# Semaphore bookkeeping rewritten: the helper class becomes a factory function with ring sizes as keywords, and the expert stage keeps one set instead of two

A Trainium2 kernel in raw Bass, reviewed for correctness before it was run.

## The reference

~~~python
import numpy as np
import jax
import jax.numpy as jnp
def _softmax(x, axis=-1):
    return jax.nn.softmax(x, axis=axis)
def _gelu(x):
    return jax.nn.gelu(x, approximate=True)
def _silu(x):
    return jax.nn.silu(x)
def _sigmoid(x):
    return jax.nn.sigmoid(x)
def _layernorm(x, axis=-1, eps=1e-05):
    m = jnp.mean(x, axis=axis, keepdims=True)
    v = jnp.var(x, axis=axis, keepdims=True)
    return (x - m) / jnp.sqrt(v + eps)
def _scatter_add(tgt, idx, src, axis=0):
    return tgt.at[idx].add(src)
def _segment_sum(src, seg, n):
    return jax.ops.segment_sum(src, seg, n)
kernel_name = 'mk_hybrid_d1_jaxref_r4_9bca28'
def setup_inputs(seed: int=0):
    np.random.seed(seed)
    _w = jnp.asarray
    def _L0_attn_a_setup():
        import jax, jax.numpy as jnp
        import numpy as np
        H = 16
        G = 4
        MAX_POS = 128
        key = jax.random.key(seed)
        ks = jax.random.split(key, 6)
        B, T, D = (8, 256, 256)
        hd = D // H
        s = 0.02
        return {'x': jax.random.normal(ks[0], (B, T, D), jnp.float32), 'Wq': jax.random.normal(ks[1], (D, D), jnp.float32) * s, 'Wk': jax.random.normal(ks[2], (hd * G, D), jnp.float32) * s, 'Wv': jax.random.normal(ks[3], (hd * G, D), jnp.float32) * s, 'Wo': jax.random.normal(ks[4], (D, D), jnp.float32) * s, 'E': jax.random.normal(ks[5], (2 * MAX_POS - 1, hd), jnp.float32) * s}
    _L0_attn_a_in = _L0_attn_a_setup()
    def _L0_attn_b_setup():
        import math
        import jax, jax.numpy as jnp
        import numpy as np
        EMBED_DIM = 256
        NUM_HEADS = 16
        HEAD_DIM = EMBED_DIM // NUM_HEADS
        def _xavier(key, fan_in, fan_out):
            lim = math.sqrt(6.0 / (fan_in + fan_out))
            return jax.random.uniform(key, (fan_out, fan_in), jnp.float32, -lim, lim)
        key = jax.random.key(seed)
        kx, kq, kk, kv, ko = jax.random.split(key, 5)
        B, L = (4, 512)
        x = jax.random.normal(kx, (B, L, EMBED_DIM), jnp.float32)
        return {'x': x, 'wq': _xavier(kq, EMBED_DIM, EMBED_DIM), 'bq': jnp.zeros((EMBED_DIM,), jnp.float32), 'wk': _xavier(kk, EMBED_DIM, EMBED_DIM), 'bk': jnp.zeros((EMBED_DIM,), jnp.float32), 'wv': _xavier(kv, EMBED_DIM, EMBED_DIM), 'bv': jnp.zeros((EMBED_DIM,), jnp.float32), 'wo': _xavier(ko, EMBED_DIM, EMBED_DIM), 'bo': jnp.zeros((EMBED_DIM,), jnp.float32)}
    _L0_attn_b_in = _L0_attn_b_setup()
    def _L0_ffn_setup():
        import math
        import jax, jax.numpy as jnp
        import numpy as np
        CAPACITY_FACTOR = 1.25
        key = jax.random.key(seed)
        ks = jax.random.split(key, 5)
        B, S, H, F, E = (4, 1024, 256, 256, 32)
        scale_in = 1.0 / math.sqrt(H)
        scale_mid = 1.0 / math.sqrt(F)
        return {'x': jax.random.normal(ks[0], (B, S, H), dtype=jnp.float32), 'w_router': jax.random.normal(ks[1], (H, E), dtype=jnp.float32) * scale_in, 'w_gate': jax.random.normal(ks[2], (E, H, F), dtype=jnp.float32) * scale_in, 'w_up': jax.random.normal(ks[3], (E, H, F), dtype=jnp.float32) * scale_in, 'w_down': jax.random.normal(ks[4], (E, F, H), dtype=jnp.float32) * scale_mid}
    _L0_ffn_in = _L0_ffn_setup()
    _d = {'L0_attn_a_x': _L0_attn_a_in['x'], 'L0_attn_a_Wq': _L0_attn_a_in['Wq'], 'L0_attn_a_Wk': _L0_attn_a_in['Wk'], 'L0_attn_a_Wv': _L0_attn_a_in['Wv'], 'L0_attn_a_Wo': _L0_attn_a_in['Wo'], 'L0_attn_a_E': _L0_attn_a_in['E'], 'L0_attn_b_wq': _L0_attn_b_in['wq'], 'L0_attn_b_bq': _L0_attn_b_in['bq'], 'L0_attn_b_wk': _L0_attn_b_in['wk'], 'L0_attn_b_bk': _L0_attn_b_in['bk'], 'L0_attn_b_wv': _L0_attn_b_in['wv'], 'L0_attn_b_bv': _L0_attn_b_in['bv'], 'L0_attn_b_wo': _L0_attn_b_in['wo'], 'L0_attn_b_bo': _L0_attn_b_in['bo'], 'L0_ffn_w_router': _L0_ffn_in['w_router'], 'L0_ffn_w_gate': _L0_ffn_in['w_gate'], 'L0_ffn_w_up': _L0_ffn_in['w_up'], 'L0_ffn_w_down': _L0_ffn_in['w_down']}
    _x0 = _d['L0_attn_a_x']
    _d['L0_attn_a_x'] = jax.random.normal(jax.random.fold_in(jax.random.key(seed), 1), (8, 1024, 256), dtype=_x0.dtype)
    del _x0
    return _d
def reference(L0_attn_a_x, L0_attn_a_Wq, L0_attn_a_Wk, L0_attn_a_Wv, L0_attn_a_Wo, L0_attn_a_E, L0_attn_b_wq, L0_attn_b_bq, L0_attn_b_wk, L0_attn_b_bk, L0_attn_b_wv, L0_attn_b_bv, L0_attn_b_wo, L0_attn_b_bo, L0_ffn_w_router, L0_ffn_w_gate, L0_ffn_w_up, L0_ffn_w_down):
    def _L0_attn_a_ref(x, Wq, Wk, Wv, Wo, E):
        import jax, jax.numpy as jnp
        import numpy as np
        H = 16
        G = 4
        MAX_POS = 128
        B, T, D = x.shape
        hd = D // H
        r = H // G
        q = (x @ Wq.T).reshape(B, T, H, hd).transpose(0, 2, 1, 3)
        k = (x @ Wk.T).reshape(B, T, G, hd)
        v = (x @ Wv.T).reshape(B, T, G, hd)
        k = jnp.repeat(k, r, axis=2).transpose(0, 2, 1, 3)
        v = jnp.repeat(v, r, axis=2).transpose(0, 2, 1, 3)
        q = q * (1.0 / hd) ** 0.5
        scores = jnp.einsum('bhqd,bhkd->bhqk', q, k)
        pos = jnp.arange(T)
        dist = jnp.clip(pos[None, :] - pos[:, None], -MAX_POS + 1, MAX_POS - 1) + MAX_POS - 1
        R = E[dist]
        bias = jnp.einsum('bhqd,kqd->bhqk', q, R)
        scores = scores + bias
        attn = jax.nn.softmax(scores, axis=-1)
        out = jnp.einsum('bhqk,bhkd->bhqd', attn, v)
        out = out.transpose(0, 2, 1, 3).reshape(B, T, D)
        return out @ Wo.T
    def _L0_attn_b_ref(x, wq, bq, wk, bk, wv, bv, wo, bo):
        import math
        import jax, jax.numpy as jnp
        import numpy as np
        EMBED_DIM = 256
        NUM_HEADS = 16
        HEAD_DIM = EMBED_DIM // NUM_HEADS
        def _xavier(key, fan_in, fan_out):
            lim = math.sqrt(6.0 / (fan_in + fan_out))
            return jax.random.uniform(key, (fan_out, fan_in), jnp.float32, -lim, lim)
        B, L, D = x.shape
        H, Dh = (NUM_HEADS, HEAD_DIM)
        def proj(w, b):
            return (jnp.einsum('bld,ed->ble', x, w) + b).reshape(B, L, H, Dh).transpose(0, 2, 1, 3)
        q, k, v = (proj(wq, bq), proj(wk, bk), proj(wv, bv))
        scale = 1.0 / math.sqrt(H)
        scores = jnp.einsum('bhqd,bhkd->bhqk', q, k) * scale
        attn = jax.nn.softmax(scores, axis=-1)
        out = jnp.einsum('bhqk,bhkd->bhqd', attn, v)
        out = out.transpose(0, 2, 1, 3).reshape(B, L, D)
        return jnp.einsum('bld,ed->ble', out, wo) + bo
    def _L0_ffn_ref(x, w_router, w_gate, w_up, w_down):
        import math
        import jax, jax.numpy as jnp
        import numpy as np
        CAPACITY_FACTOR = 1.25
        B, S, H = x.shape
        E = w_gate.shape[0]
        T = B * S
        C = int(math.ceil(CAPACITY_FACTOR * T / E))
        xt = x.reshape(T, H)
        logits = xt @ w_router
        probs = jax.nn.softmax(logits, axis=-1)
        top1 = jnp.argmax(probs, axis=-1)
        gate = jnp.take_along_axis(probs, top1[:, None], axis=1)[:, 0]
        onehot = jax.nn.one_hot(top1, E, dtype=jnp.int32)
        pos = jnp.cumsum(onehot, axis=0)[jnp.arange(T), top1] - 1
        accepted = pos < C
        slot = jnp.where(accepted, top1 * C + pos, E * C)
        buf = jnp.zeros((E * C + 1, H), dtype=x.dtype).at[slot].set(xt)
        buf = buf[:E * C].reshape(E, C, H)
        g = jnp.einsum('ech,ehf->ecf', buf, w_gate)
        u = jnp.einsum('ech,ehf->ecf', buf, w_up)
        y = jnp.einsum('ecf,efh->ech', jax.nn.silu(g) * u, w_down)
        out_tok = y.reshape(E * C, H)[jnp.clip(slot, 0, E * C - 1)]
        out_tok = jnp.where(accepted[:, None], out_tok * gate[:, None], 0.0)
        return (xt + out_tok).reshape(B, S, H)
    x = L0_attn_a_x
    x = x + _L0_attn_a_ref(_layernorm(x, axis=-1), L0_attn_a_Wq, L0_attn_a_Wk, L0_attn_a_Wv, L0_attn_a_Wo, L0_attn_a_E)
    x = x + _L0_ffn_ref(_layernorm(x, axis=-1), L0_ffn_w_router, L0_ffn_w_gate, L0_ffn_w_up, L0_ffn_w_down)
    x = x + _L0_attn_b_ref(_layernorm(x, axis=-1), L0_attn_b_wq, L0_attn_b_bq, L0_attn_b_wk, L0_attn_b_bk, L0_attn_b_wv, L0_attn_b_bv, L0_attn_b_wo, L0_attn_b_bo)
    x = x + _L0_ffn_ref(_layernorm(x, axis=-1), L0_ffn_w_router, L0_ffn_w_gate, L0_ffn_w_up, L0_ffn_w_down)
    return x
_drawn_inputs = setup_inputs
def setup_inputs(seed=0):
    import zlib
    import numpy as np
    out = dict(_drawn_inputs(seed))
    spreads = {'L0_attn_b_bq': (0.0, 2.0),
     'L0_attn_b_bk': (0.0, 2.0),
     'L0_attn_b_bv': (0.0, 0.443),
     'L0_attn_b_bo': (0.0, 0.435)}
    factors = {'L0_attn_a_Wq': 8.0,
     'L0_attn_a_Wk': 8.0,
     'L0_attn_a_Wv': 8.0,
     'L0_attn_a_Wo': 8.0,
     'L0_attn_a_E': 8.0,
     'L0_attn_b_wq': 3.224}
    for name, (base, spread) in spreads.items():
        noise = np.random.default_rng([zlib.crc32(name.encode()), seed]).standard_normal(out[name].shape)
        drawn = base * np.exp(spread * noise) if base else spread * noise
        out[name] = jnp.asarray(drawn.astype(out[name].dtype))
    for name, factor in factors.items():
        out[name] = (out[name] * factor).astype(out[name].dtype)
    return out
~~~

## The kernel before

This version passed the check below.

Parts that the change does not touch are left out, as marked.

~~~python
from contextlib import ExitStack
import concourse.bass as bass
from concourse import mybir
F32 = mybir.dt.float32
BF16 = mybir.dt.bfloat16
I32 = mybir.dt.int32
U32 = mybir.dt.uint32
ALU = mybir.AluOpType
ACT = mybir.ActivationFunctionType
AX = mybir.AxisListType
P = 128
B, T, D = 8, 1024, 256
N = B * T
NT = N // P
H, HD = 16, 16
G = 4
HG = H // G
MAX_POS = 128
NREL = 2 * MAX_POS - 1
EPS = 1e-5
E = 32
CAP = 320
CHUNK = 512
CT = CHUNK // P
KT = T // P
SPLITS = 6
KR = SPLITS * HD
KM = KR + 3
VW = 2 * HD
REL = NREL - 1 + P
RELROW = 512
UNITS = B * G * 2
HALF = T // 2
STEPS = 16
BODY = 4
MOVES = 8
class Sems:
    def __init__(self, nc, names):
        self._nc, self._stack, self._all = nc, ExitStack(), []
        for name in names.split():
            handle = self._stack.enter_context(nc.semaphore(name))
            self.__dict__[name] = handle
            self._all.append(handle)
    def ring(self, name, n):
        made = [self._stack.enter_context(self._nc.semaphore(f"{name}{k}")) for k in range(n)]
        self._all += made
        self.__dict__[name] = made
    def close(self):
        with self._nc.Block() as block:
            @block.sync
            def _(sp):
                for handle in self._all:
                    sp.sem_clear(handle)
        self._stack.close()
def wait(eng, sem, count):
    if not isinstance(count, int) or count > 0:
        eng.wait_ge(sem, count)
def wait_apart(eng, s, sem, count):
    wait(eng, sem, count)
    if not isinstance(count, int):
        eng.sem_inc(s.passed, 1)
def load_transposed(nc, kind, weights, ident):
    s = Sems(nc, "w_read w_turned w_copied")
    with ExitStack() as ctx:
        raws = [ctx.enter_context(nc.sbuf_tensor(f"{kind}_raw_{k}", [P, 2, D], F32)) for k in range(len(weights))]
        pt = ctx.enter_context(nc.psum_tensor(f"{kind}_w_pt", [P, 2, 4, P], F32))
        jobs = [(k, a) for k, (w, _, _) in enumerate(weights) for a in range(-(-w.shape[0] // P))]
        with nc.Block() as block:
            @block.sync
            def _(sp):
                for k, (w, _, _) in enumerate(weights):
                    rows = min(P, w.shape[0])
                    sp.dma_start(raws[k][0:rows, 0:w.shape[0] // rows, :],
                                 w.rearrange("(a p) d -> p a d", p=rows)).then_inc(s.w_read, 16)
            @block.tensor
            def _(pe):
                pe.wait_ge(s.w_read, 16 * len(weights))
                for n, (k, a) in enumerate(jobs):
                    rows = min(P, weights[k][0].shape[0])
                    wait(pe, s.w_copied, n - 1)
                    for half in range(2):
                        last = nc.tensor.transpose(pt[:, n % 2, half, 0:rows],
                                                   raws[k][0:rows, a, half * P:(half + 1) * P],
                                                   ident[0:rows, 0:rows])
                    last.then_inc(s.w_turned, 1)
            @block.vector
            def _(dve):
                for n, (k, a) in enumerate(jobs):
                    w, out, view = weights[k]
                    rows = min(P, w.shape[0])
                    dve.wait_ge(s.w_turned, n + 1)
                    for half in range(2):
                        dst, src = view(out[:, half, a * rows:(a + 1) * rows], pt[:, n % 2, half, 0:rows])
                        last = nc.vector.tensor_copy(dst, src)
                    last.then_inc(s.w_copied, 1)
    s.close()
def as_is(dst, src):
# ... lines 98 to 103 left out
def normalize_steps(nc, s, xc, stats, mv, rstd, xn, k):
    for t in range(CT):
        last = nc.vector.bn_stats(stats[:, t, :], xc[:, t, :])
    last.then_inc(s.stat, 1)
    wait_apart(nc.vector, s, s.stat, 2 * k + 1)
    for t in range(CT):
        last = nc.vector.bn_aggr(mv[:, t, :], stats[:, t, :])
    last.then_inc(s.stat, 1)
    nc.vector.wait_ge(s.stat, 2 * k + 2)
    nc.vector.tensor_scalar(rstd[:, 0, :], mv[:, :, 1], EPS, None, ALU.add).then_inc(s.var, 1)
    nc.vector.wait_ge(s.dev, k + 1)
    nc.vector.reciprocal(rstd[:, 2, :], rstd[:, 1, :]).then_inc(s.rec, 1)
    nc.vector.wait_ge(s.rec, k + 1)
    for t in range(CT):
        last = nc.vector.tensor_scalar(xn[:, t, :], xc[:, t, :], mv[:, t, 0:1], rstd[:, 2, t:t + 1],
                                       ALU.subtract, ALU.mult)
    last.then_inc(s.xn_ready, 1)
def project(nc, kind, x_dram, X, w, Q, K, V, ident):
    A = kind == "A"
    heads = G if A else H
    nv = heads * HD
    cols = V.shape[4]
    s = Sems(nc, "w_in bias_in stat var dev rec xn_ready turned xt_ready mm v_mm q1 qf r1 q2 q3"
                 " v_ready bias_row bias_mm bias_col ones passed")
    s.ring("x_in", 2)
    s.ring("parts_out", 4)
    s.ring("v_out", 2)
    with ExitStack() as ctx:
        def sb(name, shape, dt=F32):
            return ctx.enter_context(nc.sbuf_tensor(f"{kind}p_{name}", shape, dt))
        def psum(name, shape):
            return ctx.enter_context(nc.psum_tensor(f"{kind}p_{name}", shape, F32))
        nk = 64 if A else D
        wqT, wkT, wvT = sb("wqT", [P, 2, D]), sb("wkT", [P, 2, nk]), sb("wvT", [P, 2, nv])
        load_transposed(nc, kind, [(w["q"], wqT, by_width), (w["k"], wkT, by_half_width if A else by_width),
                             (w["v"], wvT, as_is)], ident)
        if A:
            tensors = [(0, P, 0.25, None), (1, P, 0.25, None), (2, nk, 1.0, 0), (2, nk, 1.0, 1)]
        else:
# ... lines 143 to 157 left out
        with nc.Block() as block:
            @block.sync
            def _(sp):
                if A:
                    sp.dma_start(brow[0:1, 0, 0:HD], w["E"][0:1, :]).then_inc(s.bias_in, 16)
                    sp.dma_start(brow[0:1, 1, 0:HD], w["E"][NREL - 1:NREL, :]).then_inc(s.bias_in, 16)
                else:
                    sp.dma_start(brow[0:1, 0, :], w["bq"].rearrange("(a n) -> a n", a=1)).then_inc(s.bias_in, 16)
                    sp.dma_start(brow[0:1, 1, :], w["bk"].rearrange("(a n) -> a n", a=1)).then_inc(s.bias_in, 16)
                    sp.dma_start(bv[:, :], w["bv"].rearrange("(a n) -> a n", a=1).broadcast_to([P, nv])).then_inc(s.w_in, 16)
# ... lines 168 to 193 left out
        M = len(tensors)
# ... lines 195 to 208 left out
        with nc.Block() as block:
# ... lines 210 to 289 left out
            def _(pool):
                def split(c, half, b):
                    for m, (prod, rows, scale, col) in enumerate(tensors):
                        pool.wait_ge(s.q1, M * c + (m + 1))
                        wait(pool, s.q3, M * c + (m + 1 - M))
                        nc.gpsimd.tensor_tensor(rest[0:rows, m, :], full[0:rows, m, :],
                                                part(m, rows, 0), ALU.subtract).then_inc(s.r1, 1)
                chunks(pool, [(0, split)])
            @block.tensor
            def _(pe):
                def turn(c, half, b):
                    pe.wait_ge(s.xn_ready, c + 1)
                    wait(pe, s.xt_ready, c)
                    for t in range(CT):
                        for d in range(2):
                            last = nc.tensor.transpose(pT[:, d, t * P:(t + 1) * P],
                                                       xn[:, half, t, d * P:(d + 1) * P], ident[:, :])
                    last.then_inc(s.turned, 1)
                def multiply(c, half, b):
                    pe.wait_ge(s.xt_ready, c + 1)
                    wait(pe, s.v_ready, c)
                    for t in range(CT):
                        for d in range(2):
                            last = nc.tensor.matmul(pV[:, t, :], xT[:, half, d, t * P:(t + 1) * P],
                                                    wvT[:, d, :], start=(d == 0), stop=(d == 1))
                    last.then_inc(s.v_mm, 1)
                    wait(pe, s.qf, M * c)
                    for k, (wT, at, rows) in enumerate(products):
                        for d in range(2):
                            last = nc.tensor.matmul(pR[k][0:rows, :], wT[:, d, at:at + rows],
                                                    xT[:, half, d, :], start=(d == 0), stop=(d == 1))
                        last.then_inc(s.mm, 1)
                chunks(pe, [(0, multiply), (1, turn)])
    s.close()
def relative_rows(nc, emb, rel, relrow, identF):
    s = Sems(nc, "e_in e_turned e_copied e_diff e_parts e_placed z_set z_out")
    with ExitStack() as ctx:
        raw = ctx.enter_context(nc.sbuf_tensor("e_raw", [P, 2, HD], F32))
        eT = ctx.enter_context(nc.sbuf_tensor("e_T", [HD, 2 * P], F32))
        diff = ctx.enter_context(nc.sbuf_tensor("e_diff", [HD, 2, REL], F32))
        parts = ctx.enter_context(nc.sbuf_tensor("e_parts", [HD, 3, REL], BF16))
        zeros = ctx.enter_context(nc.sbuf_tensor("e_zeros", [P, STEPS, RELROW], F32))
        pt = ctx.enter_context(nc.psum_tensor("e_pt", [P, 2, P], F32))
        with nc.Block() as block:
            @block.sync
            def _(sp):
                sp.dma_start(raw[:, 0, :], emb[0:P, :]).then_inc(s.e_in, 16)
                sp.dma_start(raw[0:NREL - P, 1, :], emb[P:NREL, :]).then_inc(s.e_in, 16)
                sp.wait_ge(s.z_set, 1)
                for r in range(relrow.shape[0]):
                    sp.dma_start(relrow[r].rearrange("q p c -> p q c"), zeros[:, :, :]).then_inc(s.z_out, 16)
                sp.wait_ge(s.e_parts, 3)
                at = 0
                for part, rows in ((2, 1), (1, 1), (0, 1), (1, 1), (0, 1), (0, 1)):
                    sp.dma_start(rel[at:at + HD, :], parts[:, part, :]).then_inc(s.e_placed, 16)
                    at += HD
                sp.wait_ge(s.e_placed, 16 * SPLITS)
                sp.wait_ge(s.z_out, 16 * relrow.shape[0])
            @block.gpsimd
            def _(pool):
                nc.gpsimd.memset(zeros[:, :, :], 0.0).then_inc(s.z_set, 1)
            @block.tensor
            def _(pe):
                pe.wait_ge(s.e_in, 32)
                nc.tensor.transpose(pt[0:HD, 0, :], raw[:, 0, :], identF[:, :])
                nc.tensor.transpose(pt[0:HD, 1, 0:NREL - P], raw[0:NREL - P, 1, :],
                                    identF[0:NREL - P, 0:NREL - P]).then_inc(s.e_turned, 1)
            @block.vector
            def _(dve):
                dve.wait_ge(s.e_turned, 1)
                nc.vector.tensor_copy(eT[:, 0:NREL], pt[0:HD, :, :].rearrange("p a b -> p (a b)")[:, 0:NREL]).then_inc(s.e_copied, 1)
                dve.wait_ge(s.e_copied, 1)
                nc.vector.tensor_scalar(diff[:, 0, 0:NREL - 1], eT[:, 1:NREL], eT[:, 0:1], None, ALU.subtract)
                nc.vector.tensor_scalar(diff[:, 0, NREL - 1:REL], eT[:, NREL - 1:NREL].broadcast_to([HD, P]),
                                        eT[:, 0:1], None, ALU.subtract).then_inc(s.e_diff, 1)
                dve.wait_ge(s.e_diff, 1)
                nc.vector.tensor_copy(parts[:, 0, :], diff[:, 0, :]).then_inc(s.e_parts, 1)
                dve.wait_ge(s.e_parts, 1)
                nc.vector.tensor_tensor(diff[:, 1, :], diff[:, 0, :], parts[:, 0, :], ALU.subtract).then_inc(s.e_diff, 1)
                dve.wait_ge(s.e_diff, 2)
                nc.vector.tensor_copy(parts[:, 1, :], diff[:, 1, :]).then_inc(s.e_parts, 1)
                dve.wait_ge(s.e_parts, 2)
                nc.vector.tensor_tensor(parts[:, 2, :], diff[:, 1, :], parts[:, 1, :], ALU.subtract).then_inc(s.e_parts, 1)
    s.close()
AHEAD_MAX = 24
AHEAD_REL = 34
AHEAD_REL_STORE = 32
AHEAD_REL_LOAD = 27
def attend(nc, kind, Q, K, V, OD, emb, RR, MD, identF, identB):
    A = kind == "A"
    names = "max_full max_free kept nm_ready ms_a ms_ready mt_full mt_copied md_out st_full probs pv_done ot_copied passed"
    s = Sems(nc, names + (" rel_full rel_copied band_ready" if A else ""))
    s.ring("qs_in", BODY)
    s.ring("m_in", BODY)
    s.ring("ks_in", 2)
    s.ring("v_in", 2)
    s.ring("od_out", 2)
    if A:
        s.ring("rel_out", 8)
        s.ring("bias_in", 4)
    NV = 1 if A else HG
    KV = 2
    with ExitStack() as ctx:
        def sb(name, shape, dt=F32):
            return ctx.enter_context(nc.sbuf_tensor(f"{kind}a_{name}", shape, dt))
        def psum(name, shape):
            return ctx.enter_context(nc.psum_tensor(f"{kind}a_{name}", shape, F32))
        qs = sb("qs", [KM, BODY, HG, HALF], BF16)
        ks = sb("ks", [KM, 2, KV if A else HG, T], BF16)
        vals = sb("vals", [P, 2, KT, NV, VW])
        probs = sb("probs", [P, 4, 2, HALF])
        osb = sb("osb", [P, 2, HALF])
        NPART = 3 if A else 2
# ... lines 403 to 442 left out
        with nc.Block() as block:
# ... lines 444 to 690 left out
            def _(act):
                def copy_relative(i, kk):
# ... lines 693 to 695 left out
                    if kk % 2 == 0:
                        wait(act, s.rel_out[(pair - 2) % 8], 16 * (4 * i + (pair - 2) // 8 + 1))
                    nc.scalar.copy(relsb[:, pair % 2, kk % 2, :], pX[:, 0:REL]).then_inc(s.rel_copied, 1)
                def copy_max(i, kk):
                    u, slot, _ = unit_of(i, kk)
# ... lines 701 to 708 left out
                def copy_out(i, kk):
                    u, slot, _ = unit_of(i, kk)
                    act.wait_ge(s.pv_done, KT * (u + 1))
                    wait(act, s.od_out[slot % 2], 16 * (2 * i + (kk // STEPS) // 2))
                    nc.scalar.copy(osb[:, slot % 2, :], pO[:, :]).then_inc(s.ot_copied, 1)
                steps(act, ([(AHEAD_REL, 1, 0, copy_relative)] if A else [])
# ... lines 715 to 719 left out
            for lag, step in stages:
                k = j + lag
                if not isinstance(i, int) or 0 <= n * i + k < 2 * B:
                    step(n * i + k, k % n, k % 2, (n // 2) * i + k // 2, i + k // n)
    body(-1)
    body(0)
    with eng.Fori(1, 2 * B // n - 1) as i:
        body(i)
    body(2 * B // n - 1)
def after_attention(nc, kind, x_dram, X, XN, LG, OD, w, identF):
    A = kind == "A"
    BN = 4
    s = Sems(nc, "w_in w_zero w_spread w_turned w_copied ones d_in bounded inverted divided wo_mm added stat var dev rec xn_ready passed"
                 " turned xt_ready routed kept logits summed")
    s.ring("o_in", BN)
    s.ring("x_in", 2)
    with ExitStack() as ctx:
        def sb(name, shape, dt=F32):
            return ctx.enter_context(nc.sbuf_tensor(f"{kind}o_{name}", shape, dt))
        def psum(name, shape):
            return ctx.enter_context(nc.psum_tensor(f"{kind}o_{name}", shape, F32))
        wo = sb("wo", [P, G, D])
        wr = sb("wr", [P, 2, E])
        with ExitStack() as once:
            raw = once.enter_context(nc.sbuf_tensor(f"{kind}o_raw", [P, 2, D], F32))
            spread = once.enter_context(nc.sbuf_tensor(f"{kind}o_spread", [P, 2, H, VW], F32))
            pw = once.enter_context(nc.psum_tensor(f"{kind}o_pw", [P, 2, G, P], F32))
            with nc.Block() as block:
                @block.sync
                def _(sp):
                    sp.dma_start(raw[:, :, :], w["o"].rearrange("(a p) d -> p a d", p=P)).then_inc(s.w_in, 16)
                    sp.dma_start(wr[:, :, :], w["r"].rearrange("(a p) e -> p a e", p=P)).then_inc(s.w_in, 16)
                    sp.wait_ge(s.w_in, 32)
                @block.vector
                def _(dve):
                    nc.vector.memset(spread[:, :, :, :], 0.0).then_inc(s.w_zero, 1)
                    dve.wait_ge(s.w_zero, 1)
                    dve.wait_ge(s.w_in, 32)
                    for a in range(2):
                        last = nc.vector.tensor_copy(spread[:, a, :, 0:HD],
                                                     raw[:, a, :].rearrange("p (h d) -> p h d", d=HD))
                    last.then_inc(s.w_spread, 1)
                    dve.wait_ge(s.w_turned, 1)
                    for a in range(2):
                        last = nc.vector.tensor_copy(wo[:, :, a * P:(a + 1) * P], pw[:, a, :, :])
                    last.then_inc(s.w_copied, 1)
                @block.tensor
                def _(pe):
                    pe.wait_ge(s.w_spread, 1)
                    for a in range(2):
                        for g in range(G):
# ... lines 771 to 784 left out
        with nc.Block() as block:
# ... lines 786 to 849 left out
            def _(pe):
                if not A:
                    pe.wait_ge(s.w_in, 48)
                pe.wait_ge(s.ones, 1)
                def project_out(c, slot, half, b, body):
                    pe.wait_ge(s.divided, c + 1)
                    wait(pe, s.added, c)
                    for t in range(CT):
                        for g in range(G):
                            last = nc.tensor.matmul(pW[:, t, :], osl[:, slot, g, t * P:(t + 1) * P], wo[:, g, :],
                                                    start=(g == 0), stop=(A and g == G - 1))
                        if not A:
                            last = nc.tensor.matmul(pW[:, t, :], ones[0:1, :], borow[0:1, :], start=False, stop=True)
                    last.then_inc(s.wo_mm, 1)
                def turn(c, slot, half, b, body):
                    pe.wait_ge(s.xn_ready, c + 1)
                    wait(pe, s.xt_ready, c)
                    for t in range(CT):
                        for d in range(2):
                            last = nc.tensor.transpose(pT[:, d, t * P:(t + 1) * P], xn[:, t, d * P:(d + 1) * P],
                                                       identF[:, :])
                    last.then_inc(s.turned, 1)
                def route(c, slot, half, b, body):
                    pe.wait_ge(s.xt_ready, c + 1)
                    wait(pe, s.logits, c)
                    for t in range(CT):
                        for d in range(2):
                            last = nc.tensor.matmul(pL[:, t, :], xT[:, d, t * P:(t + 1) * P], wr[:, d, :],
                                                    start=(d == 0), stop=(d == 1))
                    last.then_inc(s.routed, 1)
                chunk_loop(pe, [(1, project_out), (0, turn), (0, route)], BN)
    s.close()
def dispatch(nc, name, XN, LG, BUF, gate, gidx, moved, before):
    s = Sems(nc, "mask iota v a oh cum")
    with ExitStack() as ctx:
        def sb(label, shape, dt=F32):
            return ctx.enter_context(nc.sbuf_tensor(f"{name}_{label}", shape, dt))
        upper = sb("upper", [P, P], BF16)
        allone = sb("allone", [P, P], BF16)
        ei = sb("ei", [P, E])
        eint = sb("eint", [P, E], I32)
        w1, w2, w3 = (sb(f"w{k}", [P, NT * E]) for k in range(3))
        onehot = sb("onehot", [P, NT * E], BF16)
        small = sb("small", [P, 8, NT])
        sidx = sb("sidx", [P, NT], U32)
        pC = ctx.enter_context(nc.psum_tensor(f"{name}_pC", [P, NT * E], F32))
        pS = ctx.enter_context(nc.psum_tensor(f"{name}_pS", [P, NT * E], F32))
# ... lines 897 to 900 left out
        with nc.Block() as block:
            @block.gpsimd
            def _(pool):
                nc.gpsimd.memset(upper[:, :], 1.0)
                nc.gpsimd.memset(allone[:, :], 1.0).then_inc(s.mask, 1)
                pool.wait_ge(s.mask, 1)
                nc.gpsimd.affine_select(out=upper[:, :], in_=upper[:, :], compare_op=ALU.is_ge, fill=0.0,
                                        base=0, pattern=[[1, P]], channel_multiplier=-1).then_inc(s.mask, 1)
                nc.gpsimd.iota(eint[:, :], [[1, E]], base=-E, channel_multiplier=0).then_inc(s.iota, 1)
            @block.scalar
            def _(act):
# ... lines 912 to 914 left out
            def _(pe):
                pe.wait_ge(s.mask, 2)
                pe.wait_ge(s.oh, 1)
                for k in range(4):
                    cols = slice(k * 512, (k + 1) * 512)
# ... lines 920 to 968 left out
                        out=BUF, out_offset=bass.IndirectOffsetOnAxis(ap=sidx[:, t:t + 1], axis=0),
                        in_=XN[:, t, :], in_offset=None, bounds_check=E * CAP - 1,
                        oob_is_err=False).then_inc(moved[t % MOVES], 16)
                for k in range(MOVES):
                    pool.wait_ge(moved[k], before + 16 * (NT // MOVES))
    s.close()
def experts(nc, name, w, BUF, YD, identF):
    R = 4
    FULL = CAP // P
    LASTR = CAP - FULL * P
    rows_of = [P] * FULL + ([LASTR] if LASTR else [])
    TILES = len(rows_of)
    s = Sems(nc, "x_turned xt_ready gu_mm silu hidden down_mm y_ready")
    s.ring("in_x", R)
    s.ring("in_w", R)
    s.ring("y_out", 2)
    s_passed = Sems(nc, "passed")
    with ExitStack() as ctx:
        def sb(label, shape, dt=F32):
            return ctx.enter_context(nc.sbuf_tensor(f"{name}_{label}", shape, dt))
        xe = sb("xe", [P, R, TILES, D])
        wg, wu, wd = (sb(f"w{k}", [P, R, 2, D]) for k in "gud")
        xT = sb("xT", [P, 2, 2, CAP])
        sg = sb("sg", [P, 2, CAP])
        hid = sb("hid", [P, 2, 2, CAP])
        y = sb("y", [P, 2, TILES, D])
        def psum(label, shape):
            return ctx.enter_context(nc.psum_tensor(f"{name}_{label}", shape, F32))
        pT, pG, pU = psum("pT", [P, 2, 512]), psum("pG", [P, 2, 512]), psum("pU", [P, 2, 512])
# ... lines 998 to 1003 left out
                        if not isinstance(i, int) or 0 <= R * i + k < E:
                            step(R * i + k, k % R, i + k // R)
            body(-1)
            body(0)
            with eng.Fori(1, E // R - 1) as i:
                body(i)
            body(E // R - 1)
            body(E // R)
        with nc.Block() as block:
            @block.sync
            def _(sp):
                def load(e, slot, body):
                    wait_apart(sp, s_passed, s.x_turned, e - R + 1)
                    src = BUF.rearrange("(e c) d -> e c d", c=CAP)
                    sp.dma_start(xe[:, slot, 0:FULL, :],
                                 src[e, 0:FULL * P, :].rearrange("(t p) d -> p t d", p=P)).then_inc(s.in_x[slot], 16)
                    if LASTR:
                        sp.dma_start(xe[0:LASTR, slot, FULL, :], src[e, FULL * P:CAP, :]).then_inc(s.in_x[slot], 16)
                    wait_apart(sp, s_passed, s.down_mm, e - R + 1)
                    for dst, weights in ((wg, w["gate"]), (wu, w["up"]), (wd, w["down"])):
                        sp.dma_start(dst[:, slot, :, :],
                                     weights[e].rearrange("(a p) f -> p a f", p=P)).then_inc(s.in_w[slot], 16)
                def store(e, slot, body):
                    wait_apart(sp, s_passed, s.y_ready, e + 1)
                    dst = YD.rearrange("(e c) d -> e c d", c=CAP)
                    sp.dma_start(dst[e, 0:FULL * P, :].rearrange("(t p) d -> p t d", p=P),
                                 y[:, slot % 2, 0:FULL, :]).then_inc(s.y_out[slot % 2], 16)
                    if LASTR:
                        sp.dma_start(dst[e, FULL * P:CAP, :], y[0:LASTR, slot % 2, FULL, :]).then_inc(s.y_out[slot % 2], 16)
                expert_loop(sp, [(3, load), (-1, store)])
                for k in range(2):
                    sp.wait_ge(s.y_out[k], 16 * 2 * E // 2)
            @block.tensor
            def _(pe):
                def turn(e, slot, body):
                    pe.wait_ge(s.in_x[slot], 32 * (body + 1))
                    wait(pe, s.xt_ready, e)
                    at = 0
                    for t, rows in enumerate(rows_of):
# ... lines 1043 to 1045 left out
                        at += rows
                    last.then_inc(s.x_turned, 1)
                def gate_up(e, slot, body):
                    pe.wait_ge(s.in_w[slot], 48 * (body + 1))
                    pe.wait_ge(s.xt_ready, e + 1)
                    wait(pe, s.hidden, e)
                    for out, weights in ((pG, wg), (pU, wu)):
                        for f in range(2):
                            for d in range(2):
                                last = nc.tensor.matmul(out[:, f, 0:CAP], weights[:, slot, d, f * P:(f + 1) * P],
                                                        xT[:, slot % 2, d, :], start=(d == 0), stop=(d == 1))
                        last.then_inc(s.gu_mm, 1)
                def down(e, slot, body):
                    pe.wait_ge(s.hidden, e + 1)
                    wait(pe, s.y_ready, e)
                    at = 0
                    for t, rows in enumerate(rows_of):
# ... lines 1063 to 1065 left out
                        at += rows
                    last.then_inc(s.down_mm, 1)
                expert_loop(pe, [(0, gate_up), (-1, down), (1, turn)])
            @block.scalar
            def _(act):
                def copy(e, slot, body):
                    act.wait_ge(s.x_turned, e + 1)
                    wait(act, s.gu_mm, 2 * (e - 1))
                    nc.scalar.copy(xT[:, slot % 2, :, :], pT[:, :, 0:CAP]).then_inc(s.xt_ready, 1)
                def silu(e, slot, body):
                    act.wait_ge(s.gu_mm, 2 * e + 1)
                    wait(act, s.hidden, e)
                    nc.scalar.activation(sg[:, :, :], pG[:, :, 0:CAP], ACT.Silu).then_inc(s.silu, 1)
                expert_loop(act, [(0, silu), (1, copy)])
            @block.vector
            def _(dve):
                def multiply(e, slot, body):
                    dve.wait_ge(s.silu, e + 1)
                    dve.wait_ge(s.gu_mm, 2 * e + 2)
                    wait(dve, s.down_mm, e - 1)
                    nc.vector.tensor_tensor(hid[:, slot % 2, :, :], sg[:, :, :], pU[:, :, 0:CAP],
                                            ALU.mult).then_inc(s.hidden, 1)
                def copy(e, slot, body):
                    dve.wait_ge(s.down_mm, e + 1)
                    wait(dve, s.y_out[slot % 2], 32 * (2 * body + slot // 2))
                    nc.vector.tensor_copy(y[:, slot % 2, 0:FULL, :], pY[:, 0:FULL, :])
                    nc.vector.tensor_copy(y[0:LASTR, slot % 2, FULL, :], pY[0:LASTR, FULL, :]).then_inc(s.y_ready, 1)
                expert_loop(dve, [(0, multiply), (-1, copy)])
    s_passed.close()
    s.close()
def combine(nc, name, X, YD, gate, gidx, out, moved, before):
    R = MOVES
    s = Sems(nc, "combined")
    s.ring("out_sent", 4)
    with ExitStack() as ctx:
        yt = ctx.enter_context(nc.sbuf_tensor(f"{name}_yt", [P, R, D], F32))
        with nc.Block() as block:
            @block.gpsimd
            def _(pool):
                for t in range(NT):
                    wait(pool, s.combined, t - R + 1)
                    nc.gpsimd.indirect_dma_start(
                        out=yt[:, t % R, :], out_offset=None, in_=YD,
                        in_offset=bass.IndirectOffsetOnAxis(ap=gidx[:, t:t + 1], axis=0),
                        bounds_check=E * CAP - 1, oob_is_err=False).then_inc(moved[t % MOVES], 16)
            @block.vector
            def _(dve):
                for t in range(NT):
                    dve.wait_ge(moved[t % MOVES], before + 16 * (t // MOVES + 1))
                    nc.vector.scalar_tensor_tensor(out=X[:, t, :], in0=yt[:, t % R, :], scalar=gate[:, t:t + 1],
                                                   in1=X[:, t, :], op0=ALU.mult, op1=ALU.add).then_inc(s.combined, 1)
            @block.sync
            def _(sp):
                if out is not None:
                    rows = out.rearrange("b (t p) d -> p (b t) d", p=P)
                    for c in range(2 * B):
                        sp.wait_ge(s.combined, CT * (c + 1))
                        sp.dma_start(rows[:, c * CT:(c + 1) * CT, :],
                                     X[:, c * CT:(c + 1) * CT, :]).then_inc(s.out_sent[c % 4], 16)
                    for k in range(4):
                        sp.wait_ge(s.out_sent[k], 16 * (2 * B // 4))
    s.close()
def block_kernel(nc, x, a_wq, a_wk, a_wv, a_wo, emb, b_wq, b_bq, b_wk, b_bk, b_wv, b_bv, b_wo, b_bo,
                 w_router, w_gate, w_up, w_down, out):
    Q = nc.dram_tensor("q_parts", (2 * B, 3, P, T), BF16).ap()
    KA = nc.dram_tensor("ka_parts", (2, 2 * B, 3, 32, T), BF16).ap()
    KB = nc.dram_tensor("kb_parts", (2 * B, 3, P, T), BF16).ap()
    VA = nc.dram_tensor("va", (2 * B, P, 2, KT, VW), F32).ap()
    VB = nc.dram_tensor("vb", (2 * B, P, 2, KT, HG * VW), F32).ap()
    OD = nc.dram_tensor("attended", (2 * B, BODY, P, HALF), F32).ap()
    RR = nc.dram_tensor("relative_rows", (2, STEPS, P, RELROW), F32).ap()
    MD = nc.dram_tensor("maxima", (BODY, 3 * HG * 4, P), BF16).ap()
    BUF = nc.dram_tensor("expert_in", (E * CAP, D), F32).ap()
    YD = nc.dram_tensor("expert_out", (E * CAP, D), F32).ap()
    with ExitStack() as ctx:
        def sb(name, shape, dt=F32):
            return ctx.enter_context(nc.sbuf_tensor(name, shape, dt))
        identF, identB = sb("identF", [P, P]), sb("identB", [P, P], BF16)
        gate, gidx = sb("gate", [P, NT]), sb("gidx", [P, NT], U32)
        s = Sems(nc, "id_zero id_one z_set z_out")
        with nc.sbuf_tensor("zeros", [P, 2 * CAP * E * D // P // 16], F32) as zeros:
            with nc.Block() as block:
                @block.gpsimd
                def _(pool):
                    nc.gpsimd.memset(identF[:, :], 0.0).then_inc(s.id_zero, 1)
                    pool.wait_ge(s.id_zero, 1)
                    nc.gpsimd.affine_select(out=identF[:, :], in_=identF[:, :], compare_op=ALU.not_equal,
                                            fill=1.0, base=0, pattern=[[-1, P]],
                                            channel_multiplier=1).then_inc(s.id_one, 1)
                @block.vector
                def _(dve):
                    nc.vector.memset(zeros[:, :], 0.0).then_inc(s.z_set, 1)
                    dve.wait_ge(s.id_one, 1)
                    nc.vector.tensor_copy(identB[:, :], identF[:, :])
                @block.sync
                def _(sp):
                    sp.wait_ge(s.z_set, 1)
                    flat = BUF.rearrange("(n p r) d -> n p (r d)", n=8, p=P)
                    for n in range(8):
                        sp.dma_start(flat[n], zeros[:, :]).then_inc(s.z_out, 16)
                    sp.wait_ge(s.z_out, 16 * 8)
        s.close()
        wa = {"q": a_wq, "k": a_wk, "v": a_wv, "E": emb, "o": a_wo, "r": w_router}
# ... lines 1169 to 1173 left out
        X = sb("X", [P, NT, D])
        moved = [ctx.enter_context(nc.semaphore(f"moved{k}")) for k in range(MOVES)]
        for kind, w, before in (("A", wa, 0), ("B", wb, 2 * 16 * (NT // MOVES))):
# ... lines 1177 to 1179 left out
            with nc.sbuf_tensor(f"XN_{kind}", [P, NT, D], F32) as XN, \
                    nc.sbuf_tensor(f"LG_{kind}", [P, NT, E], F32) as LG:
# ... lines 1182 to 1186 left out
_INS = ["L0_attn_a_x", "L0_attn_a_Wq", "L0_attn_a_Wk", "L0_attn_a_Wv", "L0_attn_a_Wo", "L0_attn_a_E",
        "L0_attn_b_wq", "L0_attn_b_bq", "L0_attn_b_wk", "L0_attn_b_bk", "L0_attn_b_wv", "L0_attn_b_bv",
        "L0_attn_b_wo", "L0_attn_b_bo", "L0_ffn_w_router", "L0_ffn_w_gate", "L0_ffn_w_up", "L0_ffn_w_down"]
_OUTS = [((8, 1024, 256), "float32")]
def kernel(**inputs):
# ... lines 1192 to 1197 left out
    for name in _INS:
        a = _np.ascontiguousarray(inputs[name][::-1] if name == "L0_attn_a_E" else inputs[name])
        arrays[f"in_{name}_dram"] = a
        args.append(nc.dram_tensor(f"in_{name}_dram", a.shape, _mybir.dt.from_np(a.dtype), kind="ExternalInput").ap())
    for i, (shape, dtype) in enumerate(_OUTS):
        dt = _mybir.dt.from_np(_np.dtype(dtype))
        args.append(nc.dram_tensor(f"out_{i}_dram", shape, dt, kind="ExternalOutput").ap())
# ... lines 1205 to 1208 left out
~~~

## The change

The change replaces the `Sems` class and its `ring` method with one function, `semaphores(nc, names, **rings)`. The function allocates every handle, returns them in a `SimpleNamespace`, and attaches a `close` that clears and releases them. Each stage now declares its plain semaphores and its rings in one call. `experts` folds its separate `s_passed` set into `s`, as the other stages already do, so one closing block clears everything. No engine instruction of the compute or of the data movement is meant to change.

~~~diff
--- before.py
+++ after.py
@@ -1,5 +1,6 @@
 from contextlib import ExitStack
+from types import SimpleNamespace
 import concourse.bass as bass
 from concourse import mybir
 F32 = mybir.dt.float32
 BF16 = mybir.dt.bfloat16
@@ -33,35 +34,33 @@
 HALF = T // 2
 STEPS = 16
 BODY = 4
 MOVES = 8
-class Sems:
-    def __init__(self, nc, names):
-        self._nc, self._stack, self._all = nc, ExitStack(), []
-        for name in names.split():
-            handle = self._stack.enter_context(nc.semaphore(name))
-            self.__dict__[name] = handle
-            self._all.append(handle)
-    def ring(self, name, n):
-        made = [self._stack.enter_context(self._nc.semaphore(f"{name}{k}")) for k in range(n)]
-        self._all += made
-        self.__dict__[name] = made
-    def close(self):
-        with self._nc.Block() as block:
+def semaphores(nc, names, **rings):
+    stack, made = ExitStack(), {}
+    for name in names.split():
+        made[name] = stack.enter_context(nc.semaphore(name))
+    every = list(made.values())
+    for name, n in rings.items():
+        made[name] = [stack.enter_context(nc.semaphore(f"{name}{k}")) for k in range(n)]
+        every += made[name]
+    def close():
+        with nc.Block() as block:
             @block.sync
             def _(sp):
-                for handle in self._all:
+                for handle in every:
                     sp.sem_clear(handle)
-        self._stack.close()
+        stack.close()
+    return SimpleNamespace(close=close, **made)
 def wait(eng, sem, count):
     if not isinstance(count, int) or count > 0:
         eng.wait_ge(sem, count)
 def wait_apart(eng, s, sem, count):
     wait(eng, sem, count)
     if not isinstance(count, int):
         eng.sem_inc(s.passed, 1)
 def load_transposed(nc, kind, weights, ident):
-    s = Sems(nc, "w_read w_turned w_copied")
+    s = semaphores(nc, "w_read w_turned w_copied")
     with ExitStack() as ctx:
         raws = [ctx.enter_context(nc.sbuf_tensor(f"{kind}_raw_{k}", [P, 2, D], F32)) for k in range(len(weights))]
         pt = ctx.enter_context(nc.psum_tensor(f"{kind}_w_pt", [P, 2, 4, P], F32))
         jobs = [(k, a) for k, (w, _, _) in enumerate(weights) for a in range(-(-w.shape[0] // P))]
@@ -122,13 +121,10 @@
     A = kind == "A"
     heads = G if A else H
     nv = heads * HD
     cols = V.shape[4]
-    s = Sems(nc, "w_in bias_in stat var dev rec xn_ready turned xt_ready mm v_mm q1 qf r1 q2 q3"
-                 " v_ready bias_row bias_mm bias_col ones passed")
-    s.ring("x_in", 2)
-    s.ring("parts_out", 4)
-    s.ring("v_out", 2)
+    s = semaphores(nc, "w_in bias_in stat var dev rec xn_ready turned xt_ready mm v_mm q1 qf r1 q2 q3"
+                   " v_ready bias_row bias_mm bias_col ones passed", x_in=2, parts_out=4, v_out=2)
     with ExitStack() as ctx:
         def sb(name, shape, dt=F32):
             return ctx.enter_context(nc.sbuf_tensor(f"{kind}p_{name}", shape, dt))
         def psum(name, shape):
@@ -321,9 +317,9 @@
                         last.then_inc(s.mm, 1)
                 chunks(pe, [(0, multiply), (1, turn)])
     s.close()
 def relative_rows(nc, emb, rel, relrow, identF):
-    s = Sems(nc, "e_in e_turned e_copied e_diff e_parts e_placed z_set z_out")
+    s = semaphores(nc, "e_in e_turned e_copied e_diff e_parts e_placed z_set z_out")
     with ExitStack() as ctx:
         raw = ctx.enter_context(nc.sbuf_tensor("e_raw", [P, 2, HD], F32))
         eT = ctx.enter_context(nc.sbuf_tensor("e_T", [HD, 2 * P], F32))
         diff = ctx.enter_context(nc.sbuf_tensor("e_diff", [HD, 2, REL], F32))
@@ -377,17 +373,12 @@
 AHEAD_REL_LOAD = 27
 def attend(nc, kind, Q, K, V, OD, emb, RR, MD, identF, identB):
     A = kind == "A"
     names = "max_full max_free kept nm_ready ms_a ms_ready mt_full mt_copied md_out st_full probs pv_done ot_copied passed"
-    s = Sems(nc, names + (" rel_full rel_copied band_ready" if A else ""))
-    s.ring("qs_in", BODY)
-    s.ring("m_in", BODY)
-    s.ring("ks_in", 2)
-    s.ring("v_in", 2)
-    s.ring("od_out", 2)
+    rings = dict(qs_in=BODY, m_in=BODY, ks_in=2, v_in=2, od_out=2)
     if A:
-        s.ring("rel_out", 8)
-        s.ring("bias_in", 4)
+        names, rings = names + " rel_full rel_copied band_ready", dict(rings, rel_out=8, bias_in=4)
+    s = semaphores(nc, names, **rings)
     NV = 1 if A else HG
     KV = 2
     with ExitStack() as ctx:
         def sb(name, shape, dt=F32):
@@ -728,12 +719,10 @@
     body(2 * B // n - 1)
 def after_attention(nc, kind, x_dram, X, XN, LG, OD, w, identF):
     A = kind == "A"
     BN = 4
-    s = Sems(nc, "w_in w_zero w_spread w_turned w_copied ones d_in bounded inverted divided wo_mm added stat var dev rec xn_ready passed"
-                 " turned xt_ready routed kept logits summed")
-    s.ring("o_in", BN)
-    s.ring("x_in", 2)
+    s = semaphores(nc, "w_in w_zero w_spread w_turned w_copied ones d_in bounded inverted divided wo_mm"
+                   " added stat var dev rec xn_ready passed turned xt_ready routed kept logits summed", o_in=BN, x_in=2)
     with ExitStack() as ctx:
         def sb(name, shape, dt=F32):
             return ctx.enter_context(nc.sbuf_tensor(f"{kind}o_{name}", shape, dt))
         def psum(name, shape):
@@ -879,9 +868,9 @@
                     last.then_inc(s.routed, 1)
                 chunk_loop(pe, [(1, project_out), (0, turn), (0, route)], BN)
     s.close()
 def dispatch(nc, name, XN, LG, BUF, gate, gidx, moved, before):
-    s = Sems(nc, "mask iota v a oh cum")
+    s = semaphores(nc, "mask iota v a oh cum")
     with ExitStack() as ctx:
         def sb(label, shape, dt=F32):
             return ctx.enter_context(nc.sbuf_tensor(f"{name}_{label}", shape, dt))
         upper = sb("upper", [P, P], BF16)
@@ -977,13 +966,9 @@
     FULL = CAP // P
     LASTR = CAP - FULL * P
     rows_of = [P] * FULL + ([LASTR] if LASTR else [])
     TILES = len(rows_of)
-    s = Sems(nc, "x_turned xt_ready gu_mm silu hidden down_mm y_ready")
-    s.ring("in_x", R)
-    s.ring("in_w", R)
-    s.ring("y_out", 2)
-    s_passed = Sems(nc, "passed")
+    s = semaphores(nc, "x_turned xt_ready gu_mm silu hidden down_mm y_ready passed", in_x=R, in_w=R, y_out=2)
     with ExitStack() as ctx:
         def sb(label, shape, dt=F32):
             return ctx.enter_context(nc.sbuf_tensor(f"{name}_{label}", shape, dt))
         xe = sb("xe", [P, R, TILES, D])
@@ -1012,20 +997,20 @@
         with nc.Block() as block:
             @block.sync
             def _(sp):
                 def load(e, slot, body):
-                    wait_apart(sp, s_passed, s.x_turned, e - R + 1)
+                    wait_apart(sp, s, s.x_turned, e - R + 1)
                     src = BUF.rearrange("(e c) d -> e c d", c=CAP)
                     sp.dma_start(xe[:, slot, 0:FULL, :],
                                  src[e, 0:FULL * P, :].rearrange("(t p) d -> p t d", p=P)).then_inc(s.in_x[slot], 16)
                     if LASTR:
                         sp.dma_start(xe[0:LASTR, slot, FULL, :], src[e, FULL * P:CAP, :]).then_inc(s.in_x[slot], 16)
-                    wait_apart(sp, s_passed, s.down_mm, e - R + 1)
+                    wait_apart(sp, s, s.down_mm, e - R + 1)
                     for dst, weights in ((wg, w["gate"]), (wu, w["up"]), (wd, w["down"])):
                         sp.dma_start(dst[:, slot, :, :],
                                      weights[e].rearrange("(a p) f -> p a f", p=P)).then_inc(s.in_w[slot], 16)
                 def store(e, slot, body):
-                    wait_apart(sp, s_passed, s.y_ready, e + 1)
+                    wait_apart(sp, s, s.y_ready, e + 1)
                     dst = YD.rearrange("(e c) d -> e c d", c=CAP)
                     sp.dma_start(dst[e, 0:FULL * P, :].rearrange("(t p) d -> p t d", p=P),
                                  y[:, slot % 2, 0:FULL, :]).then_inc(s.y_out[slot % 2], 16)
                     if LASTR:
@@ -1090,14 +1075,12 @@
                     wait(dve, s.y_out[slot % 2], 32 * (2 * body + slot // 2))
                     nc.vector.tensor_copy(y[:, slot % 2, 0:FULL, :], pY[:, 0:FULL, :])
                     nc.vector.tensor_copy(y[0:LASTR, slot % 2, FULL, :], pY[0:LASTR, FULL, :]).then_inc(s.y_ready, 1)
                 expert_loop(dve, [(0, multiply), (-1, copy)])
-    s_passed.close()
     s.close()
 def combine(nc, name, X, YD, gate, gidx, out, moved, before):
     R = MOVES
-    s = Sems(nc, "combined")
-    s.ring("out_sent", 4)
+    s = semaphores(nc, "combined", out_sent=4)
     with ExitStack() as ctx:
         yt = ctx.enter_context(nc.sbuf_tensor(f"{name}_yt", [P, R, D], F32))
         with nc.Block() as block:
             @block.gpsimd
@@ -1141,9 +1124,9 @@
         def sb(name, shape, dt=F32):
             return ctx.enter_context(nc.sbuf_tensor(name, shape, dt))
         identF, identB = sb("identF", [P, P]), sb("identB", [P, P], BF16)
         gate, gidx = sb("gate", [P, NT]), sb("gidx", [P, NT], U32)
-        s = Sems(nc, "id_zero id_one z_set z_out")
+        s = semaphores(nc, "id_zero id_one z_set z_out")
         with nc.sbuf_tensor("zeros", [P, 2 * CAP * E * D // P // 16], F32) as zeros:
             with nc.Block() as block:
                 @block.gpsimd
                 def _(pool):
~~~

## The check

The check is the build for the chip, then a run in the instruction-level simulator with its race detector on. The run must end, and the outputs must be finite and agree with the reference within bounds. The ways it can end:

A. it passes
B. a data race: two accesses to the same memory (SBUF, PSUM or DRAM) that nothing orders, a PSUM bank conflict among them
C. a semaphore race: a wait that different increments can meet, or an increment or clear that is not ordered with a wait and can change what the wait sees
D. deadlock or hang: instructions wait on each other for ever, whether the build finds the cycle, the simulator stops, or the run times out
E. NaN or inf turns up in an output or on the way
F. wrong values: finite, but they differ from the reference by more than the check allows
G. a read of memory that was never written or still holds another tile's data, or an access out of bounds
H. the build refuses the kernel: no space, an operand or instruction that the hardware rules do not allow, or a check of the builder such as low-precision accumulation
I. the chip stops the program with an error

## The review, before the run

The change touches allocation, clearing and release of semaphores. No tile, PSUM bank, shape, dtype or DMA is edited, so the risk lies in names, counts, lifetime and the order of clears.

**The merged set in `experts` (least trusted).**
- Before, `passed` had its own set, and `s_passed.close()` ran a clear block ahead of `s.close()`. Now a single block clears all of them.
- Only the sync engine increments `passed`, through `wait_apart(sp, s, ...)` in `load` (twice) and `store` (once).
- `Fori(1, E // R - 1)` makes 6 trips of 4 experts, so 6 × 4 × 3 = 72 increments per call. The statically unrolled bodies pass integers and add none.
- Nothing waits on `passed`, so no wait can be met by the wrong increment.
- The clear runs on sync itself, in a later block, so it follows the increments in program order. `project` already keeps `passed` in its main set, with vector increments from `normalize_steps`, and that version passed.

**Does dropping one closing block remove needed ordering?** The other `experts` semaphores must be quiet when cleared.
- `x_turned` ends at 32 and the scalar `copy` waits for `e + 1`. `xt_ready` is waited to 32 by `gate_up`.
- `gu_mm` ends at 64 and vector waits for `2 * e + 2`. `silu`, `hidden` and `down_mm` each have a consumer waiting for `e + 1`. `y_ready` is waited by `store`.
- `in_x[slot]` gains 32 per expert over 8 experts per slot, and `turn` waits for `32 * (body + 1)`, up to 256. `in_w[slot]` gains 48 per expert and is waited to 384.
- `y_out[k]` gains 32 for each of 16 experts, which is 512. Sync waits for `16 * 2 * E // 2` = 512.
- Every increment is therefore consumed before the main block ends. The extra block ordered nothing further; `dispatch`, `project` and `combine` always closed with a single block.

**All uses converted.**
- The visible `Sems(` calls are in `load_transposed`, `project`, `relative_rows`, `attend`, `after_attention`, `dispatch`, `experts` (two), `combine` and `block_kernel`. Every one is replaced.
- The three `s_passed` arguments and its `close` are replaced too. The omitted six lines in `experts` fit the `pY` tile and the head of `expert_loop`, which have no need of it.
- `s` is not rebound inside `experts`.

**Names and ring sizes.**
- `project` has 22 names plus rings of 2, 4 and 2. `after_attention` has 24 names, and the re-split string keeps the space before `added`; its rings are `o_in=BN` and `x_in=2`.
- `attend` has 14 names and rings of 4, 4, 2, 2 and 2. Kind A adds three names, `rel_out=8` and `bias_in=4`, as before. The leading space in `" rel_full ..."` is kept.
- No ring name collides with a plain name of the same call, with `close`, or with the parameters `nc` and `names`.
- Handle names are still `f"{name}{k}"`, so `x_in[0]` is still `x_in0`.

**Python semantics.**
- `every` starts as a list of the plain handles and is extended by each ring, so `close` clears all handles.
- `close` captures `nc`, `every` and `stack`. The returned namespace therefore keeps the `ExitStack` alive, and no handle is released early.
- Each call makes its own closure, so the nested set in `load_transposed` cannot clear the set of `project`.

**Capacity.** The peak is in `attend` kind A, whose set has 43 semaphores. That is far below the 256 per NeuronCore in the Trainium skill's overview, and the peak is unchanged. In `experts` only the allocation position of `passed` moves, ahead of the rings; the total stays at 18.

**Across stages.** `moved` stays outside these sets and keeps its running `before` offsets. Numerics, initialisation and bounds are untouched.

A 96%, B 0.5%, C 1.5%, D 0.5%, E 0.2%, F 0.3%, G 0.2%, H 0.6%, I 0.2%.

Forecast: A

## The result

The version passed the check.

## Why

The passing run settles the outcome. The explanation rests on the printed lines and on the version before, which passed the same check.

**One closing block in place of two.** This is the only change to emitted code beyond allocation order. In `experts` the old code ran `s_passed.close()` and then `s.close()`, so the clears of the main set came one block later than now. That extra block was not what ordered them.
- The strongest precedent is `load_transposed` in the version before. For kind A it has 4 jobs, so `w_copied` ends at 4, while the tensor engine's largest wait is `wait(pe, s.w_copied, n - 1)` with n = 3, which is 2. Two vector increments meet no wait.
- The sync engine there only issues loads, and the next thing it does is the single clearing block. That passed with the race detector on, so for the detector the end of a block suffices to order other engines' increments and waits before a clear.
- `experts` is tighter still. `y_out[k]` gains 32 for each of 16 experts, which is 512, and sync waits for `16 * 2 * E // 2`, also 512.

**`passed` inside `s`.** Only sync increments it, through `eng.sem_inc(s.passed, 1)`: 6 trips × 4 experts × 3 calls, which is 72. No visible line waits on it, and sync clears it later in its own stream. A forgotten `s_passed` argument would have stopped the build with a Python error.

**Every handle cleared once.** `every = list(made.values())` is taken before the rings are added, and `every += made[name]` then adds each ring's handles.
- Had the list been taken after the loop, it would have held lists, and `sp.sem_clear(handle)` would have been given a list.
- Had the `+=` been left out, `in_x` would have kept 256. A later stage given such a handle could have passed its first waits before its data arrived.

**Lifetime.** `close` captures `stack`, `every` and `nc`, and each call makes its own closure. `load_transposed`, nested inside `project`, therefore closes only its own three handles.

**Names.** The re-split string in `after_attention` keeps the space in `" added stat ..."`. Without it, `wo_mm` and `added` would have fused into one name, and the first use of either would have failed. No ring repeats a plain name of its call, so no entry of `made` is overwritten, and no name is `close`, which `SimpleNamespace(close=close, **made)` would refuse.

**Space.** The largest visible set is `attend` kind A: 17 plain and 26 ring semaphores, 43 in all. The call of `relative_rows` is in lines left out; if it runs while the set of `attend` is open, its 8 make 51. The change alters none of these counts.

**What stays open.** How a block joins its engines is inferred from earlier passes and is not shown directly. No run with only the merged set or only the new factory is shown, so no part was tested alone (not run).

## On a chip

A simulator pass does not show that semaphores are zero when a launch starts on a chip; the Trainium skill's "DMA: Bandwidth & Descriptors" says a DMA semaphore must be 0 at first use. The code's closing blocks clear each stage's set, but no visible line clears `moved`, which the change leaves alone. A second launch on a chip was not run.

## The review in hindsight

The forecast was right. The step that decided it was isolating the merged `passed` set as the one place where emitted code changes, and counting it: 72 increments, all from sync, no waiter, and a clear in sync's own order. The check of ring sizes and names then closed the Python side.

One argument is weaker than it reads. "Every increment is therefore consumed before the main block ends" covers increments that some engine waits for. It does not by itself show that every other engine's wait on the same semaphore has run before sync clears it. What closes that gap is the end of the block.

The review pointed there with "`dispatch`, `project` and `combine` always closed with a single block". `load_transposed` would have been the sharper precedent: for kind A, `w_copied` ends at 4 while the largest wait is 2, and a single clearing block was already accepted there.

## What to carry to other kernels

When semaphore bookkeeping is refactored, compare what is emitted: which handles are allocated, which are cleared, on which engine, and how many blocks lie between the last use and the clear. If a block disappears, look for another stage in the passing version that already relied on one block fewer, preferably one with increments that nothing waits for. A precedent with engine increments says nothing about a DMA's; for those, look for a wait on the full count before the clear. For merged sets, count who increments and who waits on each moved handle, and check names for collisions and lost spaces.
